# PSUM ring slot assignment for the first two images, interleaving of their score tiles, and the order of GpSimd's start-up work

A Trainium2 kernel in raw Bass, reviewed for correctness before it was run.

## The reference

~~~python
import numpy as np
import jax
import jax.numpy as jnp
def _softmax(x, axis=-1):
    return jax.nn.softmax(x, axis=axis)
def _gelu(x):
    return jax.nn.gelu(x, approximate=True)
def _silu(x):
    return jax.nn.silu(x)
def _sigmoid(x):
    return jax.nn.sigmoid(x)
def _layernorm(x, axis=-1, eps=1e-05):
    m = jnp.mean(x, axis=axis, keepdims=True)
    v = jnp.var(x, axis=axis, keepdims=True)
    return (x - m) / jnp.sqrt(v + eps)
def _scatter_add(tgt, idx, src, axis=0):
    return tgt.at[idx].add(src)
def _segment_sum(src, seg, n):
    return jax.ops.segment_sum(src, seg, n)
kernel_name = 'mk_conv_seq_d2_conv_nchw512_r2_33354e'
def setup_inputs(seed: int=0):
    np.random.seed(seed)
    _w = jnp.asarray
    def _rec_inputs():
        import jax
        import jax.numpy as jnp
        _gk = jax.random.key(seed)
        x = -0.0003929 + 0.9999 * jax.random.normal(jax.random.fold_in(_gk, 1), (8, 256, 32, 32), jnp.float32)
        return x
    x = _rec_inputs()
    def _L0_conv_setup():
        import jax, jax.numpy as jnp
        import numpy as np
        key = jax.random.key(seed)
        ks = jax.random.split(key, 8)
        B, C, H, W = (8, 256, 32, 32)
        Cq = C // 8
        x = jax.random.normal(ks[0], (B, C, H, W), dtype=jnp.float32)
        s = 1.0 / np.sqrt(C)
        Wq = jax.random.uniform(ks[1], (Cq, C), jnp.float32, -s, s)
        bq = jax.random.uniform(ks[2], (Cq,), jnp.float32, -s, s)
        Wk = jax.random.uniform(ks[3], (Cq, C), jnp.float32, -s, s)
        bk = jax.random.uniform(ks[4], (Cq,), jnp.float32, -s, s)
        Wv = jax.random.uniform(ks[5], (C, C), jnp.float32, -s, s)
        bv = jax.random.uniform(ks[6], (C,), jnp.float32, -s, s)
        gamma = jnp.float32(0.1) * jnp.ones((1,), jnp.float32)
        return {'x': x, 'Wq': Wq, 'bq': bq, 'Wk': Wk, 'bk': bk, 'Wv': Wv, 'bv': bv, 'gamma': gamma}
    _L0_conv_all = _L0_conv_setup()
    _L0_conv_in = {k: v for k, v in _L0_conv_all.items() if k in ('Wq', 'bq', 'Wk', 'bk', 'Wv', 'bv', 'gamma')}
    del _L0_conv_all
    def _L1_conv_setup():
        import jax, jax.numpy as jnp
        import numpy as np
        import math
        GROUPS = 32
        EPS = 1e-05
        def _group_norm(x, w, b):
            B, C, H, W = x.shape
            xr = x.reshape(B, GROUPS, C // GROUPS, H, W)
            mean = xr.mean(axis=(2, 3, 4), keepdims=True)
            var = xr.var(axis=(2, 3, 4), keepdims=True)
            xn = ((xr - mean) * jax.lax.rsqrt(var + EPS)).reshape(B, C, H, W)
            return xn * w[None, :, None, None] + b[None, :, None, None]
        key = jax.random.key(seed)
        ks = jax.random.split(key, 6)
        C = 256
        B, H, W = (4, 32, 32)
        s = 1.0 / math.sqrt(C)
        return {'x': jax.random.normal(ks[0], (B, C, H, W), dtype=jnp.float32), 'norm_w': jnp.ones((C,), jnp.float32), 'norm_b': jnp.zeros((C,), jnp.float32), 'q_w': jax.random.normal(ks[1], (C, C), jnp.float32) * s, 'q_b': jnp.zeros((C,), jnp.float32), 'k_w': jax.random.normal(ks[2], (C, C), jnp.float32) * s, 'k_b': jnp.zeros((C,), jnp.float32), 'v_w': jax.random.normal(ks[3], (C, C), jnp.float32) * s, 'v_b': jnp.zeros((C,), jnp.float32), 'proj_w': jax.random.normal(ks[4], (C, C), jnp.float32) * s, 'proj_b': jnp.zeros((C,), jnp.float32)}
    _L1_conv_all = _L1_conv_setup()
    _L1_conv_in = {k: v for k, v in _L1_conv_all.items() if k in ('norm_w', 'norm_b', 'q_w', 'q_b', 'k_w', 'k_b', 'v_w', 'v_b', 'proj_w', 'proj_b')}
    del _L1_conv_all
    return {'x': x, 'L0_conv_Wq': _L0_conv_in['Wq'], 'L0_conv_bq': _L0_conv_in['bq'], 'L0_conv_Wk': _L0_conv_in['Wk'], 'L0_conv_bk': _L0_conv_in['bk'], 'L0_conv_Wv': _L0_conv_in['Wv'], 'L0_conv_bv': _L0_conv_in['bv'], 'L0_conv_gamma': _L0_conv_in['gamma'], 'L1_conv_norm_w': _L1_conv_in['norm_w'], 'L1_conv_norm_b': _L1_conv_in['norm_b'], 'L1_conv_q_w': _L1_conv_in['q_w'], 'L1_conv_q_b': _L1_conv_in['q_b'], 'L1_conv_k_w': _L1_conv_in['k_w'], 'L1_conv_k_b': _L1_conv_in['k_b'], 'L1_conv_v_w': _L1_conv_in['v_w'], 'L1_conv_v_b': _L1_conv_in['v_b'], 'L1_conv_proj_w': _L1_conv_in['proj_w'], 'L1_conv_proj_b': _L1_conv_in['proj_b']}
def reference(x, L0_conv_Wq, L0_conv_bq, L0_conv_Wk, L0_conv_bk, L0_conv_Wv, L0_conv_bv, L0_conv_gamma, L1_conv_norm_w, L1_conv_norm_b, L1_conv_q_w, L1_conv_q_b, L1_conv_k_w, L1_conv_k_b, L1_conv_v_w, L1_conv_v_b, L1_conv_proj_w, L1_conv_proj_b):
    import jax
    import jax.numpy as jnp
    def _L0_conv_ref(x, Wq, bq, Wk, bk, Wv, bv, gamma):
        import jax, jax.numpy as jnp
        import numpy as np
        B, C, H, W = x.shape
        N = H * W
        xf = x.reshape(B, C, N)
        q = jnp.einsum('oc,bcn->bno', Wq, xf) + bq
        k = jnp.einsum('oc,bcn->bon', Wk, xf) + bk[None, :, None]
        v = jnp.einsum('oc,bcn->bon', Wv, xf) + bv[None, :, None]
        energy = jnp.einsum('bnc,bcm->bnm', q, k)
        attn = jax.nn.softmax(energy, axis=-1)
        out = jnp.einsum('bcj,bij->bci', v, attn).reshape(B, C, H, W)
        return gamma[0] * out + x
    def _L1_conv_ref(x, norm_w, norm_b, q_w, q_b, k_w, k_b, v_w, v_b, proj_w, proj_b):
        import jax, jax.numpy as jnp
        import numpy as np
        import math
        GROUPS = 32
        EPS = 1e-05
        def _group_norm(x, w, b):
            B, C, H, W = x.shape
            xr = x.reshape(B, GROUPS, C // GROUPS, H, W)
            mean = xr.mean(axis=(2, 3, 4), keepdims=True)
            var = xr.var(axis=(2, 3, 4), keepdims=True)
            xn = ((xr - mean) * jax.lax.rsqrt(var + EPS)).reshape(B, C, H, W)
            return xn * w[None, :, None, None] + b[None, :, None, None]
        B, C, H, W = x.shape
        HW = H * W
        h_ = _group_norm(x, norm_w, norm_b).reshape(B, C, HW)
        q = jnp.einsum('oc,bcn->bon', q_w, h_) + q_b[None, :, None]
        k = jnp.einsum('oc,bcn->bon', k_w, h_) + k_b[None, :, None]
        v = jnp.einsum('oc,bcn->bon', v_w, h_) + v_b[None, :, None]
        scale = 1.0 / math.sqrt(C)
        attn = jnp.einsum('bct,bcs->bts', q, k) * scale
        attn = jax.nn.softmax(attn, axis=-1)
        out = jnp.einsum('bcs,bst->bct', v, attn)
        out = jnp.einsum('oc,bcn->bon', proj_w, out) + proj_b[None, :, None]
        return x + out.reshape(B, C, H, W)
    def _gn(v, G=32, eps=1e-05):
        B_, C_, H_, W_ = v.shape
        g = v.reshape(B_, G, C_ // G, H_, W_)
        m = jnp.mean(g, axis=(2, 3, 4), keepdims=True)
        s = jnp.var(g, axis=(2, 3, 4), keepdims=True)
        return ((g - m) / jnp.sqrt(s + eps)).reshape(v.shape)
    def _ln_c(v, eps=1e-06):
        m = jnp.mean(v, axis=1, keepdims=True)
        s = jnp.var(v, axis=1, keepdims=True)
        return (v - m) / jnp.sqrt(s + eps)
    def _ln_t(v, eps=1e-05):
        m = jnp.mean(v, axis=-1, keepdims=True)
        s = jnp.var(v, axis=-1, keepdims=True)
        return (v - m) / jnp.sqrt(s + eps)
    def _to_tokens(v):
        B_, C_, H_, W_ = v.shape
        return v.reshape(B_, C_, H_ * W_).transpose(0, 2, 1)
    def _from_tokens(t, like):
        B_, C_, H_, W_ = like.shape
        return t.transpose(0, 2, 1).reshape(B_, C_, H_, W_)
    x = _L0_conv_ref(x, L0_conv_Wq, L0_conv_bq, L0_conv_Wk, L0_conv_bk, L0_conv_Wv, L0_conv_bv, L0_conv_gamma)
    x = _L1_conv_ref(x, L1_conv_norm_w, L1_conv_norm_b, L1_conv_q_w, L1_conv_q_b, L1_conv_k_w, L1_conv_k_b, L1_conv_v_w, L1_conv_v_b, L1_conv_proj_w, L1_conv_proj_b)
    return x
_drawn_inputs = setup_inputs
def setup_inputs(seed=0):
    import zlib
    import numpy as np
    out = dict(_drawn_inputs(seed))
    spreads = {'L1_conv_norm_w': (1.0, 0.2),
     'L1_conv_norm_b': (0.0, 0.1),
     'L1_conv_q_b': (0.0, 0.429),
     'L1_conv_k_b': (0.0, 0.8),
     'L1_conv_v_b': (0.0, 0.1),
     'L1_conv_proj_b': (0.0, 0.1)}
    factors = {'L0_conv_Wq': 5.179,
     'L0_conv_bq': 8.0,
     'L0_conv_Wk': 5.073,
     'L0_conv_bk': 8.0,
     'L0_conv_Wv': 5.037,
     'L0_conv_bv': 8.0}
    for name, (base, spread) in spreads.items():
        noise = np.random.default_rng([zlib.crc32(name.encode()), seed]).standard_normal(out[name].shape)
        drawn = base * np.exp(spread * noise) if base else spread * noise
        out[name] = jnp.asarray(drawn.astype(out[name].dtype))
    for name, factor in factors.items():
        out[name] = (out[name] * factor).astype(out[name].dtype)
    return out
~~~

## The kernel before

This version passed the check below.

Parts that the change does not touch are left out, as marked.

~~~python
from contextlib import ExitStack
import concourse.bass as bass
from concourse import mybir
from concourse.alu_op_type import AluOpType as ALU
F32 = mybir.dt.float32
F32R = mybir.dt.float32r
ACT = mybir.ActivationFunctionType
AX_X = mybir.AxisListType.X
IMAGES, C, N = 8, 256, 1024
P = 128
CT = C // P
TILES = N // P
HALF = 512
HALVES = N // HALF
GROUP = 8
EPS = 1e-5
QK = 32
VW = C + 2
PROBS = 3
PT = 4
BANKS = CT * HALVES
class Step:
    def __init__(self, tile=None, values=None, banks_first=2, slots=(0, 1)):
        self.tile, self.values, self.banks_first, self.slots = tile, values, banks_first, slots
        self.early, self.sides, self.late = [], [], []
        self.early_log = self.log = self.shifts = self.hidden = self.hidden_lo = self.split_x = self.x_lo_mid = self.x_lo_end = None
        self.statistics = self.evacuate = self.evacuate_at_once = None
        self.take_weights = self.keep_values = self.opening = self.rest = self.low_first = False
        self.early_in_front = False
        self.hidden_mid = None
    def entries(self):
        tile = [self.tile] * bool(self.tile)
        return (self.early + tile if self.early_in_front else tile + self.early) + self.sides + self.late
PLACE = {("qk", 1, 0): 2, ("value0", 0, 2): 3, ("bias", 0, 0): 3}
PLACE.update({("weights", 0, m): 3 for m in range(4)})
PLACE.update({("keys", 0, k): 0 for k in range(2, TILES)})
PLACE.update({("scores", 1, k): 1 for k in range(7)})
PLACE.update({("qk", 2, 1): 1, ("value0", 2, 0): 1, ("scores", 2, 0): 0, ("scores", 2, 1): 0, ("value0", 2, 1): 1,
              ("query", 0, 0): 0, ("scores", 2, 2): 1, ("query", 0, 1): 0, ("scores", 2, 3): 1, ("scores", 2, 4): 1})
PLACE.update({("keys", 1, k): slot for k, slot in ((4, 0), (5, 0), (6, 1), (7, 1))})
PLACE.update({("value0", 1, m): m // 2 for m in range(3)})
PLACE.update({("value1", 0, 0): 2, ("value1", 0, 1): 3, ("value1", 0, 2): 2, ("scores", 2, 5): 3,
              ("value1", 0, 3): 2})
HOST = {("qk", 1, 1): ("qk", 1, 0), ("value0", 0, 3): ("value0", 0, 2),
        ("norm", 0, 0): ("value0", 2, 0), ("norm", 0, 1): ("value0", 2, 0)}
HOST.update({("norm", i, m): ("value0", i + 1, 3) for i in range(1, IMAGES - 1) for m in range(2)})
HOST["norm", IMAGES - 1, 1] = ("norm", IMAGES - 1, 0)
GUESTS = {}
for _guest, _host in HOST.items():
    GUESTS.setdefault(_host, []).append(_guest)
LAST = IMAGES - 1
def tiles(kind, image, ks):
    return [(kind, image, k) for k in ks]
def first_image():
    start, scores, opening = Step(slots=(0, 1, 2, 3)), Step(slots=(0, 1, 2)), Step()
    start.sides = tiles("qk", 0, (0, 1)) + tiles("value0", 0, (0, 1))
    scores.late = tiles("scores", 0, (0, 1, 2)) + tiles("value0", 0, (2,)) + tiles("scores", 0, (3,))
    scores.late += tiles("value0", 0, (3,)) + tiles("scores", 0, (4, 5, 6, 7))
    scores.keep_values = True
    opening.opening = True
    opening.sides = tiles("qk", 1, (0, 1))
    opening.late = tiles("shift", 0, (0,)) + tiles("weights", 0, (0,))
    steps = [Step(("keys", 0, k), (0, 0, k - 2) if k >= 2 else None) for k in range(TILES)]
    steps[0].rest = True
    steps[1].late = tiles("weights", 0, (1, 2, 3))
    steps[1].take_weights = True
    for k, s in enumerate((3, 4, 5, 6, 7)):
        steps[s].early = tiles("scores", 1, (k + (s > 5),))
    steps[5].late = tiles("scores", 1, (3,))
    steps[4].sides = tiles("value0", 1, (0,))
    steps[6].sides = tiles("value0", 1, (1,))
    steps[6].x_lo_end = 2, 0
    s8, s9, s10 = Step(None, (0, 0, 6)), Step(None, (0, 0, 7)), Step(("keys", 1, 1))
    s8.early = tiles("scores", 1, (6, 7))
    s8.early_log = 1
    s8.late = tiles("value0", 1, (2,))
    s9.sides = tiles("shift", 1, (0,))
    s9.late = tiles("keys", 1, (0,))
    s10.sides = tiles("bias", 0, (0,))
    s10.x_lo_end = 2, 1
    return [start, scores, opening] + steps + [s8, s9, s10]
def second_image():
    steps = [Step(("keys", 1, k), (0, 1, k - 2), 1) for k in range(2, TILES)]
    steps += [Step(None, (0, 1, 6)), Step(None, (0, 1, 7)), Step()]
    s2, s3, s4, s5, s6, s7, e8, e9, e10 = steps
    s2.banks_first = 2
    s2.sides = tiles("value0", 1, (3,))
    s2.statistics = (0, 0), (0, 1)
    s3.sides = tiles("qk", 2, (0,))
    s4.banks_first = 3
    s4.sides = tiles("qk", 2, (1,))
    s4.low_first = True
    s5.banks_first = 2
    s5.sides = tiles("value0", 2, (0,)) + tiles("norm", 0, (0,))
    s5.late = tiles("norm", 0, (1,))
    s6.early = tiles("scores", 2, (0,))
    s6.early_in_front = True
    s7.banks_first = 2
    s7.sides = tiles("scores", 2, (1,))
    s7.hidden_mid = e8.hidden_lo = 0
    e8.banks_first = 2
    e8.sides = tiles("value0", 2, (1,))
    e8.late = tiles("query", 0, (0,)) + tiles("scores", 2, (2,))
    e9.banks_first = 4
    e9.sides = tiles("scores", 2, (3,)) + tiles("query", 0, (1,))
    e10.sides = tiles("value1", 0, (0,)) + tiles("scores", 2, (4,)) + tiles("value1", 0, (1,))
    ones = [Step(("logits", 0, k), (1, 0, k - 2) if k >= 2 else None) for k in range(TILES)]
    ones[0].late = tiles("value1", 0, (2,)) + tiles("scores", 2, (5,))
    ones[1].late = tiles("value1", 0, (3,))
    ones[2].statistics, ones[3].statistics = ((1, 0),), ((1, 1),)
    ones[3].late = tiles("scores", 2, (6,))
    ones[4].sides = tiles("value0", 2, (2,))
    ones[4].late = tiles("scores", 2, (7,))
    ones[4].log = ones[5].shifts = 2
    ones[5].sides = tiles("value0", 2, (3,)) + tiles("norm", 1, (0,))
    ones[5].late = tiles("norm", 1, (1,))
    ones[6].sides = tiles("shift", 2, (0,))
    ones[5].split_x, ones[5].x_lo_end, ones[6].x_lo_mid = 3, (3, 0), (3, 1)
    return steps + ones
def turn(i):
    steps = [Step() for _ in range(2 * TILES)]
    has = lambda image: 0 <= image < IMAGES
    for s, step in enumerate(steps):
        if s < TILES and has(i):
            step.tile = ("keys", i, s)
        if s >= TILES and has(i - 1):
            step.tile = ("logits", i - 1, s - TILES)
        back = (s - 2) % (2 * TILES)
        layer, image = back // TILES, i - back // TILES - (s < 2)
        if has(image):
            step.values = (layer, image, back % TILES)
        if s < TILES:
            step.banks_first = 1
    if has(i + 1):
        steps[0].late = tiles("qk", i + 1, (0,))
        steps[3].banks_first = 0
        steps[3].sides = tiles("qk", i + 1, (1,))
        for k, s in enumerate((4, 5, 6, 7)):
            steps[s].early = tiles("scores", i + 1, (k,))
        for k, s in enumerate((8, 9, 11, 12)):
            steps[s].late = tiles("scores", i + 1, (4 + k,))
        for m, s in enumerate((9, 11, 12, 13)):
            steps[s].sides = tiles("value0", i + 1, (m,))
        steps[12].log = steps[13].shifts = i + 1
        steps[14].sides = tiles("shift", i + 1, (0,))
    if has(i - 1):
        for m, s in enumerate((4, 5)):
            steps[s].sides = tiles("query", i - 1, (m,))
        for m, s in enumerate((6, 7, 8)):
            steps[s].sides = tiles("value1", i - 1, (m,))
        last = steps[14] if has(i + 1) else steps[9]
        last.late += tiles("value1", i - 1, (3,))
        steps[1].hidden = steps[2].hidden_lo = i - 1
    if has(i + 1):
        steps[11].statistics, steps[12].statistics = ((i, 0),), ((i, 1),)
        steps[13].sides += tiles("norm", i, (0,))
        steps[13].late += tiles("norm", i, (1,))
    else:
        steps[10].statistics = (i, 0), (i, 1)
        steps[12].early, steps[12].late = tiles("norm", i, (0,)), tiles("norm", i, (1,))
        steps[12].hidden = steps[13].hidden_lo = i
        for m, s in enumerate((14, 15)):
            steps[s].late = tiles("query", i, (m,))
    if has(i + 2):
        steps[13].split_x, steps[13].x_lo_end, steps[14].x_lo_mid = i + 2, (i + 2, 0), (i + 2, 1)
    return steps
def last_image():
    logits = [("logits", LAST, k) for k in range(TILES)]
    order = [(None, (LAST - 1, TILES - 2)), (0, (LAST - 1, TILES - 1)), (1, (LAST, 0)), (2, (LAST, 1)), (3, None),
             (4, (LAST, 2)), (5, (LAST, 3)), (6, None), (7, (LAST, 4))] + [(None, (LAST, k)) for k in (5, 6, 7)]
    steps = [Step(None if tile is None else logits[tile], values and (1,) + values) for tile, values in order]
    steps[0].sides, steps[0].late = tiles("value1", LAST, (0,)), tiles("value1", LAST, (1,))
    steps[2].early, steps[3].early = tiles("value1", LAST, (2,)), tiles("value1", LAST, (3,))
    return steps
STEPS = first_image() + second_image() + [step for i in range(2, IMAGES) for step in turn(i)] + last_image()
RING_NO, SLOT, BEFORE, TILE_NO, PHASE_NO = {}, {}, {}, {}, {}
_given, _last = {slot: -1 for slot in range(4)}, {}
for _n, _step in enumerate(STEPS):
    for _entry in _step.entries():
        RING_NO[_entry] = len(RING_NO)
        if _entry in HOST:
            SLOT[_entry], BEFORE[_entry] = SLOT[HOST[_entry]], None
            continue
        _slot = PLACE.get(_entry, min(_step.slots, key=_given.get))
        SLOT[_entry], BEFORE[_entry] = _slot, _last.get(_slot)
        _given[_slot], _last[_slot] = RING_NO[_entry], _entry
        if _entry[0] in ("keys", "logits"):
            TILE_NO[_entry] = len(TILE_NO)
    if _step.values:
        _layer, _image, _k = _step.values
        if _k == 0:
            PHASE_NO[_layer, _image] = len(PHASE_NO)
            for _slot in (2, 3):
                BEFORE[_layer, _image, _slot] = _last.get(_slot)
                _last[_slot] = ("phase", PHASE_NO[_layer, _image], _slot)
        if _k == TILES - 1:
            if _layer == 0 and _image >= 2:
                STEPS[_n + 1].evacuate = (_layer, _image)
            else:
                _step.evacuate_at_once = (_layer, _image)
TILE_OF = list(TILE_NO)
LOW_FIRST = [("logits", i, TILES - 1) for i in range(LAST)] + [("logits", LAST, k) for k in (1, 2, 3, 5, 6)]
def reader(entry):
    kind, image, m = entry
    return {
        "scores": ("scores_exp", image * TILES + m + 1),
        "keys": ("keys_exp", image * TILES + m + 1),
        "logits": ("logits_exp", image * TILES + m + 1),
        "qk": ("qk_split", image * 2 + m + 1),
        "value0": ("value0_split", image * 4 + m - 3) if image else ("value0_taken", m + 1) if m < 2 else ("value0_kept", 1),
        "query": ("query_split", image * 2 + m + 1),
        "value1": ("v1_full", image * 4 + m + 1),
        "shift": ("shift_read", image + 1),
# ... lines 214 to 224 left out
SEMAPHORES = (
# ... lines 226 to 232 left out
def build(nc, x, wqk_t, bqk, bk0, wv0_t, bv0, gamma, norm_w, norm_b, wq, bq, wk, bk, wv, bv, wp_t, bp,
          ident, group, y):
    with ExitStack() as ctx:
        def sb(name, shape, dt=F32):
            return ctx.enter_context(nc.sbuf_tensor(name, shape, dt))
# ... lines 238 to 245 left out
        res1 = sb("res1", [P, CT, N])
        query_hi, query_lo = pair("query", [P, CT, N])
        v0_hi, v0_lo = pair("v0", [P, TILES, C])
        v1_hi, v1_lo = pair("v1", [P, TILES, C])
# ... lines 250 to 297 left out
        ring = ctx.enter_context(nc.psum_tensor("ring", [P, 4, N], F32))
# ... lines 299 to 325 left out
        S = {name: ctx.enter_context(nc.semaphore(name)) for name in SEMAPHORES}
# ... lines 327 to 336 left out
        def _(sp):
# ... lines 338 to 346 left out
                                        (wp_f, by_tile(wp_t)), (bq_s[:], bq), (bk_s[:], bk),
                                        (bv_s[:], bv), (bp_s[:], bp), (nw_s[:], norm_w), (nb_s[:], norm_b),
                                        (group_s[:], group)))):
                for dst, src in loads:
                    sp.dma_start(dst, src).then_inc(S[ready], 16)
            def load(i):
                sp.wait_ge(S["res0_ready"], i - 1)
                sp.dma_start(x_in[i % 2][:], x_v[i]).then_inc(x_loaded[i % 2], 16)
            def store(i):
                for b, (half, ct) in enumerate(bank_of):
                    sp.wait_ge(S["pv_read"], PHASE_NO[1, i] * BANKS + b + 1)
                    sp.dma_start(y_v[i][:, ct, half_cols[half]], res1[:, ct, half_cols[half]]).then_inc(S["y_stored"], 16)
            sp.wait_ge(S["x_split"], 2)
            load(2)
            load(3)
            for i in range(IMAGES):
                store(i)
                if i + 4 < IMAGES:
                    load(i + 4)
            sp.wait_ge(S["y_stored"], IMAGES * BANKS * 16)
        @block.gpsimd
        def _(pool):
            G = nc.gpsimd
            links = [0]
            def link(ins):
                links[0] += 1
                ins.then_inc(S["pool_link"], 1)
                pool.wait_ge(S["pool_link"], links[0])
            def first_split_x():
                pool.wait_ge(x_loaded[1], x_loads(1))
                hi, lo = x_split(1)
                for half in range(HALVES):
                    cols = half_cols[half]
                    G.tensor_copy(hi[:, :, cols], x_in[1][:, :, cols]).then_inc(S["x_hi"], 1)
                    pool.wait_ge(S["x_hi"], 2 + half + 1)
                    G.tensor_tensor(lo[:, :, cols], x_in[1][:, :, cols], hi[:, :, cols].bitcast(F32),
                                    ALU.subtract).then_inc(S["x_split"], 1)
            def coefficients(i):
                pool.wait_ge(S["norm_read"], 2 * (i + 1))
                link(G.tensor_tensor(rstd[:], var_eps[:], neg_half[:], ALU.pow))
                link(G.tensor_tensor(norm_a[:], rstd[:], nw_s[:], ALU.mult))
                link(G.tensor_tensor(norm_t[:], group_mean[:], norm_a[:], ALU.mult))
                G.tensor_tensor(norm_c[:], nb_s[:], norm_t[:], ALU.subtract).then_inc(S["coef_ready"], 1)
                pool.wait_ge(S["coef_ready"], i + 1)
            def hidden(i):
                if i > 0:
                    pool.wait_ge(S["h_split"], CT * i)
                for ct in range(CT):
                    G.tensor_scalar(h_f[:, ct], x1[:, ct], norm_a[:, ct:ct + 1], norm_c[:, ct:ct + 1],
                                    ALU.mult, ALU.add).then_inc(S["h_full"], 1)
            def residual1(i):
                pool.wait_ge(S["bias_read"], 1)
                if i > 0:
                    pool.wait_ge(S["y_stored"], 16 * BANKS * i)
                for ct in range(CT):
                    last = G.tensor_scalar(res1[:, ct], x1[:, ct], unit[:], bp_s[:, ct:ct + 1], ALU.mult, ALU.add)
                last.then_inc(S["res1_ready"], 1)
            def residual0(i):
                if i > 0:
                    pool.wait_ge(S["res1_ready"], i)
                    pool.wait_ge(S["h_hi"], CT * i)
                for ct in range(CT):
                    last = G.tensor_scalar(x1[:, ct], x_in[i % 2][:, ct], unit[:], gbv[:, ct:ct + 1],
                                           ALU.mult, ALU.add)
                last.then_inc(S["res0_ready"], 1)
            def split_value1(i, m):
                pool.wait_ge(S["v1_hi"], 4 * i + m + 1)
                hi, lo = value1_split(i, 2 * m)
                G.tensor_tensor(lo[:, 0:2], v1_f[:, m % 2], hi[:, 0:2].bitcast(F32),
                                ALU.subtract).then_inc(S["value1_split"], 1)
            def small_things():
                for j in range(2):
                    G.memset(k4[j][96:98].bitcast(F32), 1.0).then_inc(S["small_ready"], 1)
                    pool.wait_ge(S["small_ready"], j + 1)
                pool.wait_ge(S["wv0_loaded"], 16 * 4)
                link(G.tensor_copy(wv0_hi[:], wv0_f))
                G.tensor_tensor(wv0_lo[:], wv0_f, wv0_hi[:].bitcast(F32), ALU.subtract).then_inc(S["v0_weights"], 1)
                G.tensor_copy(ident_r[:], ident_s[:]).then_inc(S["small_ready"], 1)
                link(G.tensor_scalar(gbv[:], bv0_s[:], gamma_s[:], None, ALU.mult))
            def first_values0(m):
                two = slice(2 * m, 2 * m + 2)
                if m < 2:
                    pool.wait_ge(S["value0_taken"], m + 1)
                else:
                    pool.wait_ge(S["value0_kept"], 1)
                src = kept_values(m)
                link(G.tensor_copy(v0_hi[:, two], src))
                G.tensor_tensor(v0_lo[:, two], src, v0_hi[:, two].bitcast(F32),
                                ALU.subtract).then_inc(S["value0_first"], 1)
            def bias_rows():
                pool.wait_ge(S["weights_loaded"], 16 * 11)
                for rows, b in ((bv_rows, bv_s), (bq_rows, bq_s)):
                    for ct in range(CT):
                        G.tensor_scalar(rows[:, ct], ones[:], b[:, ct:ct + 1], None,
                                        ALU.mult).then_inc(S["rows_ready"], 1)
            def split_weights():
                pool.wait_ge(S["weights_read"], 2)
                for hi, lo, src in ((wqq_hi[:], wqq_lo[:], wqq_f), (wpv_hi[:, :, 0:C], wpv_lo[:, :, 0:C], wpv_f)):
                    link(G.tensor_copy(hi, src))
                    G.tensor_tensor(lo, src, hi.bitcast(F32), ALU.subtract).then_inc(S["weights_split"], 1)
            G.memset(ones[:], 1.0).then_inc(S["ones_ready"], 1)
            G.memset(neg_half[:], -0.5).then_inc(S["ones_ready"], 1)
            G.memset(unit[:], 1.0).then_inc(S["ones_ready"], 1)
            pool.wait_ge(S["ones_ready"], 3)
            small_things()
            for m in range(2):
                first_values0(m)
            first_split_x()
            pool.wait_ge(S["shift_ready"], 1)
            bias_rows()
            for m in (2, 3):
                first_values0(m)
            pool.wait_ge(S["value0_first"], 4)
            pool.wait_ge(S["x0_loaded"], 16)
            pool.wait_ge(x_loaded[0], x_loads(0))
            residual0(0)
            pool.wait_ge(x_loaded[0], x_loads(2))
            pool.wait_ge(S["ring_ready"], RING_NO["value0", 0, 3] + 1)
            for half in range(HALVES):
                G.tensor_copy(x_hi[:, :, half_cols[half]],
                              x_in[0][:, :, half_cols[half]]).then_inc(S["x_hi"], 1)
            split_weights()
            for i in range(IMAGES):
                coefficients(i)
                if i == 0:
                    pool.wait_ge(S["weights_split"], 2)
                hidden(i)
                if i < LAST:
                    residual1(i)
                    residual0(i + 1)
                for m in range(4):
                    split_value1(i, m)
            residual1(LAST)
        @block.tensor
        def _(pe):
            mm = nc.tensor.matmul
            def wait(name, n):
                pe.wait_ge(S[name], n)
            def wait_read(entry):
                for got in [entry] + GUESTS.get(entry, []):
                    wait(*reader(got))
                    if got[0] == "qk":
                        wait("key_hi", 2 * got[1] + got[2] + 1)
            def keep_busy(out, passes):
                for _ in range(passes):
                    mm(out[:, 0:P], ones[:], ones[:], start=True, stop=True)
            def three(out, w_hi, w_lo, m_hi, m_lo, first, last):
                mm(out, w_hi, m_hi, start=first, stop=False)
                mm(out, w_hi, m_lo, start=False, stop=False)
                return mm(out, w_lo, m_hi, start=False, stop=last)
            def scores(i, k, out):
                if k == 0:
                    wait("qk_split", 2 * i + 2)
                    wait("key_hi", 2 * i + 2)
                rows = slice(k * P, (k + 1) * P)
                for cols in half_cols:
                    last = mm(out[:, cols], q4[i % 2][0:96, rows], k4[i % 2][0:96, cols], start=True, stop=True)
                return last
            def keys(i, k, out):
                if i < 2 and k == 0:
                    wait("small_ready", 3)
                if k == 0:
                    wait("shift_read", i + 1)
                rows = slice(k * P, (k + 1) * P)
                for cols in half_cols:
                    last = mm(out[:, cols], k4[i % 2][0:98, rows], q4[i % 2][0:98, cols], start=True, stop=True)
                return last
            def logits(i, k, out):
                if k == 0:
                    wait("query_split", 2 * i + 2)
                rows = slice(k * P, (k + 1) * P)
                (q_hi, q_lo), (hi, lo) = query_split(i), h_split(i)
                for cols in half_cols:
                    for ct in range(CT):
                        last = three(out[:, cols], q_hi[:, ct, rows], q_lo[:, ct, rows],
                                     hi[:, ct, cols], lo[:, ct, cols], ct == 0, ct == CT - 1)
                return last
            def move_shift(i, out):
                if i == 0:
                    wait("small_ready", 3)
                wait("shift_ready", i + 1)
                for k in range(TILES):
                    last = mm(out[0:2, k * P:(k + 1) * P], shift_pair[:, k], ident_r[:], start=True, stop=True)
                return last
            def project_qk(i, m, out):
                if i == 0 and m == 0:
                    wait("layer0_split", 1)
                wait("x_split", 2 * i + m + 1)
                hi, lo = x_split(i)
                for ct in range(CT):
                    last = three(out, wqk_hi[:, ct], wqk_lo[:, ct], hi[:, ct, half_cols[m]],
                                 lo[:, ct, half_cols[m]], ct == 0, ct == CT - 1)
                return last
            def project_value0(i, m, out):
                if i == 0 and m == 0:
                    wait("v0_weights", 1)
                hi, lo = x_split(i)
                for j in range(2):
                    for ct in range(CT):
                        w = (slice(None), ct, slice((2 * m + j) * P, (2 * m + j + 1) * P))
                        last = three(out[:, j * C:(j + 1) * C], hi[w], lo[w], wv0_hi[:, ct], wv0_lo[:, ct],
                                     ct == 0, ct == CT - 1)
                return last
            def project_query(i, m, out):
                if m == 0:
                    wait("h_split", CT * (i + 1))
                    if i == 0:
                        wait("weights_split", 2)
                hi, lo = h_split(i)
                for cols in half_cols:
                    for ct in range(CT):
                        w = (slice(None), ct, slice(m * P, (m + 1) * P))
                        last = three(out[:, cols], wqq_hi[w], wqq_lo[w], hi[:, ct, cols], lo[:, ct, cols],
# ... lines 560 to 601 left out
            def fill(entry):
# ... lines 603 to 605 left out
                if before and not (kind == before[0] == "weights"):
                    wait_read(before)
                if kind == "scores":
                    last = scores(i, m, out)
                elif kind == "keys":
                    last = keys(i, m, out)
                elif kind == "logits":
                    last = logits(i, m, out)
                elif kind == "shift":
                    last = move_shift(i, out)
                elif kind == "qk":
                    last = project_qk(i, m, half_place(entry))
                elif kind == "value0":
                    last = project_value0(i, m, half_place(entry))
                elif kind == "query":
                    last = project_query(i, m, out)
                elif kind == "value1":
# ... lines 623 to 630 left out
            def values(tile, banks):
                layer, i, k = tile
                p, phase = TILE_NO[("keys", "logits")[layer], i, k], PHASE_NO[layer, i]
                v_hi, v_lo = value1_split(i, k) if layer else (v0_hi[:, k:], v0_lo[:, k:])
                if k % 2 == 0 and 0 in banks:
# ... lines 636 to 659 left out
            for now in STEPS:
                front = [now.tile] * bool(now.tile)
                for entry in now.early + front if now.early_in_front else front + now.early:
                    fill(entry)
                if now.values:
# ... lines 665 to 667 left out
                if now.values:
                    values(now.values, range(now.banks_first, BANKS))
                for entry in now.late:
                    fill(entry)
        @block.scalar
        def _(act):
# ... lines 674 to 688 left out
            def exponent(tile):
                kind, i, k = tile
                p, slot = TILE_NO[tile], SLOT[tile]
                if p >= PROBS:
                    act.wait_ge(S["p_split"], p - PROBS + 1)
                if kind == "keys":
                    act.wait_ge(S["ring_ready"], RING_NO[tile] + 1)
                    activation(prob[:, p % PROBS], ring[:, slot], ACT.Exp).then_inc(S["keys_exp"], 1)
# ... lines 697 to 700 left out
            def prob_hi(tile):
                kind, i, k = tile
                p = TILE_NO[tile]
                if p >= PT:
                    name, n = values_done(TILE_OF[p - PT])
                    act.wait_ge(S[name], n)
                if kind == "keys":
                    act.wait_ge(S["keys_exp"], i * TILES + k + 1)
                    copy(pt_hi[p % PT][:], prob[:, p % PROBS]).then_inc(S["p_hi"], 1)
# ... lines 710 to 726 left out
            def project_hi(entry):
                kind, i, m = entry
                out = ring[:, SLOT[entry]]
                if kind == "value1":
                    act.wait_ge(S["v1_full"], 4 * i + m + 1)
                    copy(value1_split(i, 2 * m)[0][:, 0:2], v1_f[:, m % 2]).then_inc(S["v1_hi"], 1)
                if kind == "query":
                    act.wait_ge(S["ring_ready"], RING_NO[entry] + 1)
                    activation(query_split(i)[0][:, m], out, ACT.Identity,
                               bias=query_b[:, m:m + 1]).then_inc(S["query_hi"], 1)
                if kind == "value0":
                    act.wait_ge(S["ring_ready"], RING_NO[entry] + 1)
                    got = half_place(entry).rearrange("p (j n) -> p j n", j=2)
                    if i == 0 and m < 2:
                        copy(v1_f[:, m], got).then_inc(S["value0_taken"], 1)
                    elif i:
                        copy(v0_hi[:, 2 * m:2 * m + 2], got).then_inc(S["value0_hi"], 1)
                if kind == "qk":
                    query_part(entry)
                    key_part(entry)
# ... lines 747 to 757 left out
            def opening():
                log_sums(0)
                for m in range(2):
                    query_part(("qk", 1, m))
                shift_rows(("shift", 0, 0))
                key_part(("qk", 1, 0))
            def follow(entry):
                if entry[0] == "keys":
                    exponent(entry)
                    prob_hi(entry)
                elif entry[0] == "scores":
                    row_sums(entry)
                elif entry[0] == "shift":
# ... lines 771 to 774 left out
            for now in STEPS:
# ... lines 776 to 781 left out
                elif now.tile:
                    follow(now.tile)
                for entry in now.early:
                    follow(entry)
                if now.early_log is not None:
# ... lines 787 to 791 left out
                if logits:
                    prob_hi(now.tile)
                for entry in now.late:
                    follow(entry)
                if now.log is not None:
                    log_sums(now.log)
                if now.rest:
                    key_part(("qk", 1, 1))
                if now.split_x is not None:
                    split_x(now.split_x)
# ... lines 802 to 804 left out
        def _(dve):
            V = nc.vector
# ... lines 807 to 851 left out
            def project_lo(entry):
# ... lines 853 to 858 left out
                if kind == "bias":
                    biases(SLOT[entry])
                if kind == "query":
                    dve.wait_ge(S["query_hi"], 2 * i + m + 1)
                    hi, lo = query_split(i)
                    V.scalar_tensor_tensor(lo[:, m], out, query_b[:, m:m + 1], hi[:, m].bitcast(F32),
                                           ALU.add, ALU.subtract).then_inc(S["query_split"], 1)
                if kind == "value0" and i:
                    dve.wait_ge(S["value0_hi"], 4 * i + m - 3)
                    two = slice(2 * m, 2 * m + 2)
                    V.tensor_tensor(v0_lo[:, two], half_place(entry).rearrange("p (j n) -> p j n", j=2),
                                    v0_hi[:, two].bitcast(F32), ALU.subtract).then_inc(S["value0_split"], 1)
                if kind == "qk":
                    key_part(entry)
                    query_part(entry)
# ... lines 874 to 893 left out
            def keep_values():
                dve.wait_ge(S["ring_ready"], RING_NO["value0", 0, 3] + 1)
                both = ring[:, SLOT["value0", 0, 2]].rearrange("p (j n) -> p j n", j=2)
                V.tensor_copy(x1[:, 0, :].rearrange("p (j n) -> p j n", j=2), both).then_inc(S["value0_kept"], 1)
            def opening():
                shifts(0)
                for m in range(2):
                    key_part(("qk", 1, m))
                for m in range(2):
                    query_part(("qk", 1, m))
            def row_max(entry):
                kind, i, k = entry
                src = ring[:, SLOT[entry]]
                dve.wait_ge(S["ring_ready"], RING_NO[entry] + 1)
                if kind == "scores":
                    V.tensor_reduce(neg_max0[:, k:k + 1], src, AX_X, ALU.max, negate=True).then_inc(S["scores_max"], 1)
                else:
# ... lines 911 to 917 left out
            def prob_lo(tile):
# ... lines 919 to 921 left out
                dve.wait_ge(S["p_hi"], p + 1)
                if kind == "keys":
                    V.tensor_tensor(lo[:], src, hi[:].bitcast(F32), ALU.subtract).then_inc(S["p_split"], 1)
                else:
# ... lines 926 to 946 left out
            def evacuate(layer, i):
                first = PHASE_NO[layer, i] * BANKS
                dve.wait_ge(S[("res0_ready", "res1_ready")[layer]], i + 1)
                for b, (half, ct) in enumerate(bank_of):
                    cols = half_cols[half]
                    dve.wait_ge(S["pv_ready"], first + b + 1)
# ... lines 953 to 966 left out
            def follow(entry):
                if entry[0] == "keys":
                    prob_lo(entry)
                elif entry[0] == "scores":
                    row_max(entry)
                elif entry[0] == "norm":
# ... lines 973 to 977 left out
            for now in STEPS:
# ... lines 979 to 987 left out
                if logits:
                    row_max(now.tile)
                early_norm = [entry for entry in now.early if entry[0] == "norm"]
                for entry in early_norm:
                    norm(entry)
# ... lines 993 to 996 left out
                if now.hidden_lo is not None:
                    split_hidden(now.hidden_lo)
                for entry in now.early:
                    if entry not in early_norm:
                        follow(entry)
                if now.early_log is not None:
                    shifts(now.early_log)
                first = [entry for entry in now.sides if entry[0] in ("qk", "norm", "bias")]
                if now.low_first:
                    prob_lo(now.tile)
# ... lines 1007 to 1018 left out
                for entry in first:
                    if entry[0] == "norm":
                        follow(entry)
                for entry in now.sides + now.late:
                    if entry not in first:
                        follow(entry)
# ... lines 1025 to 1032 left out
def kernel(x, L0_conv_Wq, L0_conv_bq, L0_conv_Wk, L0_conv_bk, L0_conv_Wv, L0_conv_bv, L0_conv_gamma,
# ... lines 1034 to 1057 left out
    args = {name: nc.dram_tensor(f"in_{name}", a.shape, mybir.dt.from_np(a.dtype), kind="ExternalInput").ap()
            for name, a in arrays.items()}
    args["y"] = nc.dram_tensor("out_y", (IMAGES, C, N), F32, kind="ExternalOutput").ap()
# ... lines 1061 to 1064 left out
~~~

## The change

The change shortens the start of the pipeline. Image 0's key tiles and image 1's score tiles swap ring slots 0 and 1, so `keys 0 2` follows `keys 0 0` and the first score tile of image 1 can enter one step earlier. In the second image, image 2's scores 0..4 use slot 0, while its q/k projections, its first two `value0` projections and image 0's queries use slot 1. GpSimd splits image 1's input into high and low parts before it splits image 0's values, so image 1's q/k projection has its operands sooner.

~~~diff
--- before.py
+++ after.py
@@ -32,14 +32,14 @@
         tile = [self.tile] * bool(self.tile)
         return (self.early + tile if self.early_in_front else tile + self.early) + self.sides + self.late
 PLACE = {("qk", 1, 0): 2, ("value0", 0, 2): 3, ("bias", 0, 0): 3}
 PLACE.update({("weights", 0, m): 3 for m in range(4)})
-PLACE.update({("keys", 0, k): 0 for k in range(2, TILES)})
-PLACE.update({("scores", 1, k): 1 for k in range(7)})
-PLACE.update({("qk", 2, 1): 1, ("value0", 2, 0): 1, ("scores", 2, 0): 0, ("scores", 2, 1): 0, ("value0", 2, 1): 1,
-              ("query", 0, 0): 0, ("scores", 2, 2): 1, ("query", 0, 1): 0, ("scores", 2, 3): 1, ("scores", 2, 4): 1})
+PLACE.update({("keys", 0, k): 1 for k in range(2, TILES)})
+PLACE.update({("scores", 1, k): 0 for k in range(7)})
+PLACE.update({("value0", 1, 0): 1, ("value0", 1, 1): 1, ("value0", 1, 2): 0})
 PLACE.update({("keys", 1, k): slot for k, slot in ((4, 0), (5, 0), (6, 1), (7, 1))})
-PLACE.update({("value0", 1, m): m // 2 for m in range(3)})
+PLACE.update({("scores", 2, k): 0 for k in range(5)})
+PLACE.update({entry: 1 for entry in (("qk", 2, 1), ("value0", 2, 0), ("value0", 2, 1), ("query", 0, 0), ("query", 0, 1))})
 PLACE.update({("value1", 0, 0): 2, ("value1", 0, 1): 3, ("value1", 0, 2): 2, ("scores", 2, 5): 3,
               ("value1", 0, 3): 2})
 HOST = {("qk", 1, 1): ("qk", 1, 0), ("value0", 0, 3): ("value0", 0, 2),
         ("norm", 0, 0): ("value0", 2, 0), ("norm", 0, 1): ("value0", 2, 0)}
@@ -53,21 +53,20 @@
     return [(kind, image, k) for k in ks]
 def first_image():
     start, scores, opening = Step(slots=(0, 1, 2, 3)), Step(slots=(0, 1, 2)), Step()
     start.sides = tiles("qk", 0, (0, 1)) + tiles("value0", 0, (0, 1))
-    scores.late = tiles("scores", 0, (0, 1, 2)) + tiles("value0", 0, (2,)) + tiles("scores", 0, (3,))
-    scores.late += tiles("value0", 0, (3,)) + tiles("scores", 0, (4, 5, 6, 7))
+    scores.late = tiles("scores", 0, (0, 1, 2)) + tiles("value0", 0, (2,)) + tiles("scores", 0, (3, 4, 5))
+    scores.late += tiles("value0", 0, (3,)) + tiles("scores", 0, (6, 7))
     scores.keep_values = True
     opening.opening = True
     opening.sides = tiles("qk", 1, (0, 1))
     opening.late = tiles("shift", 0, (0,)) + tiles("weights", 0, (0,))
     steps = [Step(("keys", 0, k), (0, 0, k - 2) if k >= 2 else None) for k in range(TILES)]
     steps[0].rest = True
     steps[1].late = tiles("weights", 0, (1, 2, 3))
     steps[1].take_weights = True
-    for k, s in enumerate((3, 4, 5, 6, 7)):
-        steps[s].early = tiles("scores", 1, (k + (s > 5),))
-    steps[5].late = tiles("scores", 1, (3,))
+    for k in range(6):
+        steps[k + 2].early = tiles("scores", 1, (k,))
     steps[4].sides = tiles("value0", 1, (0,))
     steps[6].sides = tiles("value0", 1, (1,))
     steps[6].x_lo_end = 2, 0
     s8, s9, s10 = Step(None, (0, 0, 6)), Step(None, (0, 0, 7)), Step(("keys", 1, 1))
@@ -99,9 +98,9 @@
     s7.sides = tiles("scores", 2, (1,))
     s7.hidden_mid = e8.hidden_lo = 0
     e8.banks_first = 2
     e8.sides = tiles("value0", 2, (1,))
-    e8.late = tiles("query", 0, (0,)) + tiles("scores", 2, (2,))
+    e8.late = tiles("scores", 2, (2,)) + tiles("query", 0, (0,))
     e9.banks_first = 4
     e9.sides = tiles("scores", 2, (3,)) + tiles("query", 0, (1,))
     e10.sides = tiles("value1", 0, (0,)) + tiles("scores", 2, (4,)) + tiles("value1", 0, (1,))
     ones = [Step(("logits", 0, k), (1, 0, k - 2) if k >= 2 else None) for k in range(TILES)]
@@ -448,11 +447,11 @@
             G.memset(neg_half[:], -0.5).then_inc(S["ones_ready"], 1)
             G.memset(unit[:], 1.0).then_inc(S["ones_ready"], 1)
             pool.wait_ge(S["ones_ready"], 3)
             small_things()
+            first_split_x()
             for m in range(2):
                 first_values0(m)
-            first_split_x()
             pool.wait_ge(S["shift_ready"], 1)
             bias_rows()
             for m in (2, 3):
                 first_values0(m)
~~~

## The check

The check is the build for the chip, then a run in the instruction-level simulator with its race detector on. The run must end, and the outputs must be finite and agree with the reference within bounds. The ways it can end:

A. it passes
B. a data race: two accesses to the same memory (SBUF, PSUM or DRAM) that nothing orders, a PSUM bank conflict among them
C. a semaphore race: a wait that different increments can meet, or an increment or clear that is not ordered with a wait and can change what the wait sees
D. deadlock or hang: instructions wait on each other for ever, whether the build finds the cycle, the simulator stops, or the run times out
E. NaN or inf turns up in an output or on the way
F. wrong values: finite, but they differ from the reference by more than the check allows
G. a read of memory that was never written or still holds another tile's data, or an access out of bounds
H. the build refuses the kernel: no space, an operand or instruction that the hardware rules do not allow, or a check of the builder such as low-precision accumulation
I. the chip stops the program with an error

## The review, before the run

**Ring slots, first image.** The start step gives `qk 0 0`, `qk 0 1`, `value0 0 0` and `value0 0 1` slots 0 to 3. Scores 0..7 of image 0 take 0,1,2,0,1,2,0,1. Moving `value0 0 3` behind `scores 0 5` changes only ring numbers, and every reader looks those up in `RING_NO`. It sits in its host's slot 3, so no new wait arises.

After `shift 0 0` in slot 0, `keys 0 0` takes slot 1 and `keys 0 1` takes slot 0. Then `keys 0 2` (slot 1) waits for `keys 0 0`, and `scores 1 0` (slot 0) waits for `keys 0 1`. Both are read by ACT in earlier steps.

**Score tiles one step earlier.** `scores 1 0` needs `qk_split` ≥ 4 and `key_hi` ≥ 4. The last key part on ACT is `rest` in step 0, which does not depend on step 2. `row_max` overwrites `neg_max0` only after `shifts(0)` in DVE's own order. No cycle found.

**Second image.** Slot 0 carries `keys 1 2..5`, then `scores 2 0..4`. Slot 1 carries `value0 1 3`, `qk 2 0`, `qk 2 1`, `value0 2 0` with its norm guests, `keys 1 6`, `keys 1 7`, `value0 2 1`, `query 0 0` and `query 0 1`. Each predecessor is consumed by ACT and DVE in an earlier step, or earlier in the same one. `e8.late` is read in the order in which PE fills it. From `logits 0 0` on, the default choice mirrors the old slots. Each slot is two whole banks, so the swap creates no new bank sharing.

**Values.** `value0 1 0` still rewrites v0 tiles 0 and 1 after `values(0,0,1)`, because PE completes in order. The arithmetic is unchanged.

**GpSimd start-up: the least trusted place.** `first_split_x()` now runs directly after `small_things()`. Two counters are shared between images 0 and 1.

- `x_split`: PE waits `2 * i + m + 1`, so ≥ 1 and ≥ 2 for image 0, and SP waits ≥ 2 before `load(2)`. GpSimd's two increments for image 1 are meant to be numbers 3 and 4.
- `x_hi`: `pool.wait_ge(S["x_hi"], 2 + half + 1)` shows that image 0 contributes two increments, and GpSimd's should be 3 and 4.

In the old order, `first_values0(0)` first waited for `value0_taken`. ACT raises that only after PE filled `value0 0 0`, and PE fills it after passing `x_split` ≥ 2. This chain put every image-0 increment and PE's waits before GpSimd touched either counter.

In the new order, GpSimd's first `x_hi` increment follows only the constants, `wv0_loaded` and `x_loaded[1]`. Nothing visible makes image 1's load depend on image 0's split. So an image-0 wait on `x_hi` ≥ 1 or ≥ 2 can be met by image 1's copy.

GpSimd's later wait for `x_hi` ≥ 3 does need both image-0 high halves, but not the second low half. `x_split` can therefore be 1 from image 0's first half plus 1 from GpSimd. PE's ≥ 2 then passes while image 0's second low half is still being written. SP's ≥ 2 is ambiguous in the same way.

In practice image 0 arrives first and GpSimd's two-input subtract is slow (the Trainium skill, "GPSIMD Engine Reference", gives about 2.6 cycles per element). The numbers would probably come out right, but an ordering check does not accept timing. The engines meet only through semaphores (the Trainium skill, "Trainium Architecture — The Big Picture").

**Remaining doubt.** The issue of image 1's load and image 0's split lie in omitted lines. A gate there on `x_split` ≥ 2 would close the hole. If `x_split(1)` shares bytes with early staging, the lost order would also be a data race. The reorder itself creates no deadlock, since ACT's image-0 high parts need nothing from `first_values0`.

Chances: A 0.23, B 0.08, C 0.61, D 0.03, E 0.01, F 0.02, G 0.01, H 0.01, I 0.00.

Forecast: C.

## The result

The version failed with a semaphore race.

~~~text
SemaphoreRace: Pool (I-169) increments semaphore 133:x_hi from 2 to 3 and is not ordered after DVE (I-6035)'s wait for it >= 1, which can be met by Activation (I-4853) (incremented it to 1) and also by this update: on hardware the wait may pass after either.
~~~

## The repair

A later version passed the same check. Against the failing version:

~~~diff
--- before.py
+++ after.py
@@ -442,18 +442,19 @@
                 pool.wait_ge(S["weights_read"], 2)
                 for hi, lo, src in ((wqq_hi[:], wqq_lo[:], wqq_f), (wpv_hi[:, :, 0:C], wpv_lo[:, :, 0:C], wpv_f)):
                     link(G.tensor_copy(hi, src))
                     G.tensor_tensor(lo, src, hi.bitcast(F32), ALU.subtract).then_inc(S["weights_split"], 1)
             G.memset(ones[:], 1.0).then_inc(S["ones_ready"], 1)
             G.memset(neg_half[:], -0.5).then_inc(S["ones_ready"], 1)
             G.memset(unit[:], 1.0).then_inc(S["ones_ready"], 1)
             pool.wait_ge(S["ones_ready"], 3)
             small_things()
+            pool.wait_ge(S["x_split"], 2)
             first_split_x()
             for m in range(2):
                 first_values0(m)
             pool.wait_ge(S["shift_ready"], 1)
             bias_rows()
             for m in (2, 3):
                 first_values0(m)
             pool.wait_ge(S["value0_first"], 4)
             pool.wait_ge(S["x0_loaded"], 16)
~~~

## Why

**The fault.** Image 0 and image 1 share one counter, `x_hi`. Image 0's high halves bring it to 1 and 2. GpSimd's copies for image 1 bring it to 3 and 4, as its own wait assumes: `pool.wait_ge(S["x_hi"], 2 + half + 1)`. The tool shows Activation making the increment to 1 and DVE waiting for `>= 1`. The DVE and Activation code for image 0 is left out above, but both engines are named in the message.

A wait for `>= 1` does not see who counted. It is sound only if image 1's increments cannot stand in for the image 0 increment that the wait is meant for.

**The order before the change.** GpSimd ran `first_values0(0)` and `first_values0(1)` before `first_split_x()`.

- `first_values0` waits on `value0_taken`.
- ACT raises `value0_taken` after `ring_ready` for `value0 0 m`.
- PE fills that tile after `qk 0 0` and `qk 0 1`, because `start.sides` lists them first.
- `project_qk` waits `x_split` ≥ 2 * 0 + m + 1, that is 1 and then 2.
- Image 0's low halves give those two increments, after DVE's waits on `x_hi`. This last link is inferred from the same pattern in `first_split_x`.

The `value0_taken` wait therefore also ordered the `x_hi` counter.

**After the change.** `first_split_x()` stands directly after `small_things()`. GpSimd's increment then follows only the constants, `wv0_loaded`, `small_ready`, `pool_link` and `x_loaded[1]`. The tool shows that none of these orders it after DVE's wait. In the simulated run the increment took the counter "from 2 to 3", so image 0 was ahead in time. The checker asks for order, and there was none.

**The repair.** It adds one line before `first_split_x()`: `pool.wait_ge(S["x_split"], 2)`.

Only image 0 can meet this wait. GpSimd's own `x_split` increments come later in its program. Image 2 cannot be split yet, because `load(2)` waits `res0_ready` ≥ 1, which GpSimd raises later still, in `residual0(0)`.

At `x_split` = 2 both low halves of image 0 are done, so, on the same inference, DVE has passed its `x_hi` waits for them. GpSimd's increment is now ordered after those waits. This is a cure: the hazard is gone, and the check has not merely been hidden. It also keeps the new order, with image 1's split before `first_values0`.

**What has no part in it.** The new entries in `PLACE`, the moved score tiles, the later `value0 0 3` and the exchange in `e8.late` all stay in the repaired version, which passes.

**Not settled.** The tool names one race. Whether `x_split` was also racy in the failing version, as the review argued for PE and SP, no run shows. The left-out lines also hide when image 1's load is issued relative to image 0's.

## On a chip

It could do harm: if image 1's load and GpSimd's copy finished before Activation's first high half, DVE's wait could pass too early. If its left-out code then works as `first_split_x` does, DVE would subtract a high half not yet written and give wrong low parts. That rests on the printed code and on the tool's "on hardware the wait may pass after either"; engines meet only through semaphores (the Trainium skill, "Trainium Architecture — The Big Picture"). In the simulated run image 0's two increments came first, so how likely the bad order is on a chip is not shown.

## The review in hindsight

The review was right, on the counter the tool named. The deciding step was to ask what the moved call had stood behind: "In the old order, `first_values0(0)` first waited for `value0_taken`." It followed that wait back through ACT and PE to `x_split` ≥ 2, and saw that the new place lost the whole chain. It then listed what still came before the first `x_hi` increment and concluded that an image-0 wait "can be met by image 1's copy", which is the tool's complaint.

It also refused to let timing close the question: "an ordering check does not accept timing". The message's "from 2 to 3" bears this out, since the counts came in the expected order and the check still failed.

It kept a fair reservation about a gate in the omitted load lines; the run shows that none orders GpSimd's increment after the DVE wait. Its further claim about `x_split`, with PE's ≥ 2 met by one increment from each image, is argued from the code but neither confirmed nor refuted by the run. Its clearing of the ring slots held, as the repaired version keeps them and passes.

## What to carry to other kernels

When a call is moved earlier on one engine, list every wait it used to stand behind, including waits on semaphores that seem to belong to other data, and follow each to what it ordered. Where two producers on different engines count on one semaphore, show that no wait meant for the earlier producer can be met with the help of the later producer's increments, for instance because those are ordered after that wait. Counts that come out in the expected order in a run prove no such order. A wait on the earlier work's completion, placed before the moved call, can restore it without undoing the move.
